# A change to a kernel

A Trainium2 kernel in raw Bass. Each change is traced through the code before it is run; then its result is given, and at the end why.

## The kernel

This version passes the check below. Parts that the changes do not touch are left out, as marked.

~~~python
from contextlib import ExitStack
import numpy as np
import concourse.bass as bass
from concourse import mybir
F32 = mybir.dt.float32
BF16 = mybir.dt.bfloat16
F32R = mybir.dt.float32r
ALU = mybir.AluOpType
ACT = mybir.ActivationFunctionType
AX = mybir.AxisListType
P = 128
D = 256
DC = D // P
T = 1024
KT = T // P
BANK = 512
EPS = 1e-5
FAR = -1e30
def wait(engine, sem, value):
    if not isinstance(value, int) or value > 0:
        engine.wait_ge(sem, value)
def tile_stats(nc, X, STATS, t):
    nc.vector.bn_stats(STATS[:, t, :], X[:, t, :])
def ln_scales(nc, STATS, MEAN, RS, tag, loads=None, consts=None):
    with ExitStack() as ctx:
        VE, DM, SD, R0, R1 = (STATS[:, :, i] for i in (0, 3, 1, 4, 2))
        var_ready = ctx.enter_context(nc.semaphore(f"var_ready_{tag}"))
        sd_ready = ctx.enter_context(nc.semaphore(f"sd_ready_{tag}"))
        with nc.Block() as block:
# ... lines 30 to 38 left out
            def _(dve):
                nc.vector.tensor_tensor(MEAN[:, :], STATS[:, :, 1], STATS[:, :, 4], ALU.add)
                nc.vector.tensor_tensor(DM, STATS[:, :, 1], STATS[:, :, 4], ALU.subtract)
# ... lines 42 to 61 left out
            def _(act):
                act.wait_ge(var_ready, 1)
                nc.scalar.activation(SD, VE, ACT.Sqrt).then_inc(sd_ready, 1)
class DenseParts:
    COLS = 64
    SLOTS = 6
    def __init__(self, nc, ctx, Wg, Wu):
        self.nc = nc
        self.weights = Wg, Wu
        self.FB = Wg.shape[1] // P
        self.DOWN = 8
        self.UNITS = self.DOWN + 2 * self.FB
        self.scratch = nc.dram_tensor("dense_scratch", [self.UNITS, P, 2, DC, P], F32).ap()
        self.pieces = [(i, f, c, h) for i in range(2) for f in range(self.FB) for c in range(DC)
                       for h in range(P // self.COLS)]
        self.raw_in = ctx.enter_context(nc.semaphore("dense_raw_in"))
        self.high_made = ctx.enter_context(nc.semaphore("dense_high_made"))
        self.low_made = ctx.enter_context(nc.semaphore("dense_low_made"))
        self.stored = ctx.enter_context(nc.semaphore("dense_stored"))
# ... lines 81 to 97 stand in the diff
                       parts[:, :, :].bitcast(F32)).then_inc(self.stored, 16)
def causal_attention(nc, x, X, STATS, MEAN, RS, B, Wq, Wk, Wv, ident, dense):
    H, HS = Wq.shape[0], Wq.shape[2]
    HH = H // 2
    HV = HS + 1
    G = 4
    NPAIR = HH // 2
    PARTS_Q = (0, 0, 1)
    PARTS_K = (0, 1, 0)
    KR = len(PARTS_Q) * HS
    KW = 62
    KM = KW + 2
    SCALE = 1.0 / float(np.sqrt(D))
    NS = 2 * B
    MAXB = [((4, 0),), ((0, 0), (4, 1)), ((5, 0),), ((1, 0), (5, 1)), ((6, 0),), ((2, 0),), ((7, 0),), ((6, 1),),
            ((3, 0),), ((7, 1),)]
    GROUPS = [(g, c, kt) for g in range(2) for c in range(2) for kt in range(4 * (c + 1))]
    NG = len(GROUPS)
# ... lines 116 to 137 left out
    def pair_load(pair):
        parts = MAXB[pair[0][4]]
        return 0.48 + len(parts) * width(*parts[0]) / BANK
    def step(n):
        pieces = []
        for i in range(NG * n, NG * (n + 1)):
            pieces += [("s", i, 0), ("s", i, 1)]
            if i >= LAG:
                pieces.append(("v", i - LAG))
                if GROUPS[(i - LAG) % NG][2] == 0 and i > LAG:
                    pieces.append(("o", phase(i - LAG) - 1))
# ... lines 149 to 151 left out
        for units, at in ((ahead[:-4], turns), (ahead[-4:], projected), (value_units(n + 1), weighed)):
            first, last = at or (0, 0)
            spread += [(first + (last - first) * k / (len(units) - 1), unit) for k, unit in enumerate(units)]
# ... lines 155 to 157 left out
        whole = sum(pe_time(u) for u in pieces if u[0] in "sv")
        rest, spent = [], 0.0
        for u in pieces:
# ... lines 161 to 166 left out
        units = (maxima(0, 1)[EARLY:] if n == 0 else []) + maxima(n + 1, 0) + maxima(n + 1, 1)
        pairs = [units[k:k + 2] for k in range(0, len(units), 2)]
# ... lines 169 to 186 left out
    EARLY = 12
# ... lines 188 to 197 left out
    MASKED = [i for i in range(NG * NS) if GROUPS[i % NG][2] // 4 == GROUPS[i % NG][1]]
    with ExitStack() as ctx:
        def sb(name, shape, dt=F32):
            return ctx.enter_context(nc.sbuf_tensor(name, shape, dt))
        def sem(name):
            return ctx.enter_context(nc.semaphore(name))
        wq = sb("wq_sb", [P, DC, 2, HS, HH])
        wk = sb("wk_sb", [P, DC, 2, HS, HH])
        wv = sb("wv_sb", [P, DC, H, HS])
        IH = sb("ident_halves", [P, 2, P], BF16)
        MH = sb("mask_halves", [P, P], BF16)
        XT = sb("xnT", [P, DC, T])
        V = sb("values", [P, 2, KT, HH * HV + 32 - HV])
        QS = sb("q_stack", [P, 2, NPAIR, T], F32R)
        KS = sb("k_stack", [P, 2, NPAIR, T], F32R)
        PT = sb("probsT", [P, NPT, G, BANK])
        PC = sb("split_parts", [P, 3, 2, BANK], F32R)
        XN = sb("xn", [P, 2, D])
        M2 = sb("maxima", [P, HH, 2 * KT])
        NM = sb("row_max", [P, 2, G * KT])
# ... lines 218 to 226 stand in the diff
        ST = [ctx.enter_context(nc.psum_tensor(f"scoresT{i}", [P, 2, BANK], F32)) for i in range(2)]
        PV = ctx.enter_context(nc.psum_tensor("pv", [P, BANK], F32))
        stack_d = nc.dram_tensor("stack_scratch", [2, 2, KR, HH, T], F32).ap()
        max_d = nc.dram_tensor("max_scratch", [2, 2, 2, G * KT, P], F32).ap()
        x_in = sem("x0_in")
        later_in = [sem(f"x{b}_in") for b in range(1, B)]
        var_ready = sem("var_ready_a0")
        sd_ready = sem("sd_ready_a0")
        weights_in = sem("weights_in")
        weights_turned = sem("weights_turned")
        values_filled = sem("values_filled")
        rows_filled = [sem(f"rows_filled{hf}") for hf in range(2)]
# ... lines 239 to 262 left out
        def load_batch(queue, b, signal, parts=1):
            n = KT // parts
            for i in range(parts):
# ... lines 266 to 269 left out
        def _(sp):
            def store_parts(n, units=range(4)):
                if n >= 2 and 0 in units:
                    for g in range(2):
                        sp.wait_ge(stacks_in[n % 2][g], 16 * 4 * (n // 2))
                for u in units:
                    side, c = divmod(u, 2)
# ... lines 277 to 332 left out
        def _(pool):
# ... lines 334 to 345 left out
                                    base=0, pattern=[[-1, P]], channel_multiplier=1).then_inc(masks_made, 1)
            for h in range(2):
                nc.gpsimd.affine_select(out=IH[:, h, :], in_=IH[:, h, :], compare_op=ALU.not_equal, fill=1.0,
                                        base=64 * h, pattern=[[-1, P]], channel_multiplier=1).then_inc(masks_made, 1)
            pool.wait_ge(values_filled, 1)
            pool.wait_ge(masks_made, 3)
            pool.dma_start(MH[64:P, :], MH[0:64, :]).then_inc(halves_copied, 16)
            pool.dma_start(IH[64:P, :, :], IH[0:64, :, :]).then_inc(halves_copied, 16)
            fill_rows(1)
            for k, i in enumerate(MASKED):
                pool.wait_ge(probs_ready, 2 * i + 2)
                at = first_query(*GROUPS[i % NG][1:])
# ... lines 358 to 367 stand in the diff
                if k >= 3:
                    pe.wait_ge(freed[BY_ACT[k - 3]], NFREE[k - 3])
            def turn_x(k, n, t):
                pe.wait_ge(xn_ready, KT * (n // 2) + t + 1)
                bank_free(k)
                for c in range(DC):
                    mm = nc.tensor.transpose(F[k % 3][:, c * P:(c + 1) * P], XN[:, t % 2, c * P:(c + 1) * P], ident[:, :])
                mm.then_inc(front_done, 1)
            def values(k, n, q):
                bank_free(k)
                hf = n % 2
                for t in range(4):
# ... lines 380 to 383 left out
            def project(k, n, u):
                side, q = divmod(u, 2)
# ... lines 386 to 417 left out
            def turn_maxima(k, n, g):
                pe.wait_ge(rowmax_ready, 2 * n + g + 1)
                bank_free(k)
                nc.tensor.transpose(F[k % 3][0:G * KT, 0:P], NM[:, g, :], ident[:, :]).then_inc(front_done, 1)
# ... lines 422 to 427 left out
            front = {"x": turn_x, "w": values, "p": project, "m": score_rows, "t": turn_maxima, "o": turn_out}
            def scores(i, pr):
# ... lines 430 to 433 left out
                wait(pe, probs_ready, 2 * i + pr - 1)
# ... lines 435 to 442 left out
            def weigh(i):
                n, (g, c, kt) = i // NG, GROUPS[i % NG]
                if i in MASKED:
                    pe.wait_ge(masked, MASKED.index(i) + 1)
                else:
                    pe.wait_ge(probs_ready, 2 * i + 2)
                if kt == 0:
                    wait(pe, out_ready, phase(i))
# ... lines 451 to 456 left out
            for unit in ORDER:
# ... lines 458 to 461 left out
                else:
                    front[unit[0]](KF[unit], *unit[1:])
        @block.scalar
        def _(act):
            def copy_out(ph):
# ... lines 467 to 469 left out
                nc.scalar.activation(OS[:, ph % 2, :], PV[:, :], ACT.Copy).then_inc(out_ready, 1)
            def turn_x(k, n, t):
                act.wait_ge(front_done, k + 1)
                nc.scalar.activation(XT[:, :, t * P:(t + 1) * P], F[k % 3][:, 0:D].rearrange("p (c t) -> p c t", c=DC),
                                     ACT.Copy).then_inc(freed[True], 1)
            def values(k, n, q):
# ... lines 476 to 480 left out
                nc.scalar.activation(V[:, n % 2, 4 * q:4 * q + 4, 0:HH * HV].rearrange("p t (h d) -> p t h d", h=HH)[:, :, :, 0:HS],
                                     F[k % 3][:, :].rearrange("p (t h d) -> p t h d", t=4, h=HH), ACT.Copy)\
                  .then_inc(freed[True], 1)
            def project(k, n, u):
                at, uses = (4 * n + u) % 3, (4 * n + u) // 3
                wait(act, parts_stored[at], 16 * 3 * uses)
                act.wait_ge(front_done, k + 1)
                nc.scalar.activation(PC[:, at, 0, :], F[k % 3][:, :], ACT.Copy).then_inc(rounded, 1)
            def exponential(i, pr):
                g, c, kt = GROUPS[i % NG]
                at = first_query(c, kt)
                act.wait_ge(scores_ready, 2 * i + pr + 1)
                if pr == 0:
                    wait(act, pv_done, i - NPT + 1)
                nc.scalar.activation(PT[:, i % NPT, 2 * pr:2 * pr + 2, at:BANK], ST[pr][:, :, at:BANK], ACT.Exp,
                                     scale=SCALE).then_inc(probs_ready, 1)
                if pr == 1 and i in HIGH_AT:
                    dense.high_part(act, RAW, PARTS, HIGH_AT[i])
                if pr == 1 and kt == 1 and i >= NG // 6:
                    if phase(i) - 1 == LN_AT + 1:
                        deviations(2)
                    copy_out(phase(i) - 1)
            def deviations(i):
# ... lines 504 to 510 stand in the diff
                for c in range(DC):
                    nc.scalar.activation(turned[:, c], raw[:, c], ACT.Copy).then_inc(weights_turned, 1)
            front = {"x": turn_x, "w": values, "p": project}
            for unit in ORDER:
                if unit[0] == "s":
                    exponential(*unit[1:])
                elif unit[0] in front:
                    front[unit[0]](KF[unit], *unit[1:])
                if unit == ("p", 1, 2):
                    deviations(1)
            copy_out(4 * NS - 1)
        @block.vector
        def _(dve):
# ... lines 524 to 527 left out
            def ln_begin(i):
# ... lines 529 to 533 left out
                nc.vector.tensor_tensor(dm, S[:, :, 1], S[:, :, 4], ALU.subtract)
# ... lines 535 to 562 left out
            def norm(b, t):
                at = KT * b + t
                nc.vector.tensor_scalar(XN[:, t % 2, :], X[:, at, :], MEAN[:, at:at + 1], RS[:, at:at + 1],
                                        ALU.subtract, ALU.mult).then_inc(xn_ready, 1)
# ... lines 567 to 573 left out
            def project(k, n, u):
                dve.wait_ge(rounded, SPLITS.index(("p", n, u)) + 1)
                at = (4 * n + u) % 3
                nc.vector.tensor_tensor(PC[:, at, 1, :], F[k % 3][:, :], PC[:, at, 0, :].bitcast(F32), ALU.subtract)\
                  .then_inc(freed[False], 1)
            def row_max(k, n, g, pr, i, e):
                h = G * g + 2 * pr + e
                w, parts = width(*MAXB[i][0]), len(MAXB[i])
# ... lines 582 to 584 left out
                nc.vector.tensor_reduce(dst, F[k % 3][:, 0:parts * w].rearrange("p (a k) -> p a k", a=parts), AX.X, ALU.max)\
                  .then_inc(freed[False], 1)
                if (pr, i, e) == (1, len(MAXB) - 1, 1):
                    dve.drain()
                    both = M2[:, G * g:G * (g + 1), :].rearrange("p h (t c) -> p h t c", c=2)
                    nc.vector.tensor_tensor(NM[:, g, :].rearrange("p (h t) -> p h t", h=G), both[:, :, :, 0],
                                            both[:, :, :, 1], ALU.max).then_inc(rowmax_ready, 1)
            def turn_maxima(k, n, g):
                wait(dve, maxp_stored, 16 * (2 * n + g))
# ... lines 594 to 597 left out
                nc.vector.scalar_tensor_tensor(out=MP[:, 1, :], in0=turned, scalar=-1.0, in1=MP[:, 0, :].bitcast(F32),
                                               op0=ALU.mult, op1=ALU.subtract).then_inc(freed[False], 1)
                dve.drain()
                dve.sem_inc(maxp_ready, 1)
            def add_out(k, ph):
                n, g, c = ph // 4, ph // 2 % 2, ph % 2
                b, hf = divmod(n, 2)
# ... lines 605 to 619 left out
            front = {"x": turn_x, "p": project, "m": row_max, "t": turn_maxima, "o": add_out}
            for unit in FRONT:
                if unit[0] in front:
                    front[unit[0]](KF[unit], *unit[1:])
# ... lines 624 to 635 left out
def expert_weights(nc, WQ, KY, DN, loaded, MT, DP, WQT, KB, ident, later_loads, dense):
    NK, _, H, KD = KY.shape
# ... lines 638 to 643 left out
    with ExitStack() as ctx:
        PS = [ctx.enter_context(nc.psum_tensor(f"prep{i}", [P, BANK], F32)) for i in range(4)]
        filled = ctx.enter_context(nc.semaphore("prep_filled"))
        copied_dve = ctx.enter_context(nc.semaphore("prep_copied_dve"))
        copied_act = ctx.enter_context(nc.semaphore("prep_copied_act"))
        high = ctx.enter_context(nc.semaphore("prep_high"))
        zeroed = ctx.enter_context(nc.semaphore("prep_zeroed"))
        with nc.Block() as block:
            @block.sync
            def _(sp):
                later_loads(sp)
                for b in range(NB):
                    sp.wait_ge(copied_dve, copies(NC + b))
                    sp.dma_start(dense.scratch[b], DP[:, b, :, :, :].bitcast(F32)).then_inc(dense.down_stored, 16)
# ... lines 658 to 693 left out
            def _(dve):
# ... lines 695 to 707 left out
                for b in range(NB):
                    dve.wait_ge(high, b + 1)
                    ps = PS[(NC + b) % 4]
                    nc.vector.tensor_tensor(DP[:, b, 1, :, :], ps[:, 0:D].rearrange("p (c e) -> p c e", c=DC),
                                            DP[:, b, 0, :, :].bitcast(F32), ALU.subtract).then_inc(copied_dve, 1)
                for c in range(DC):
                    dve.wait_ge(high, NB + c + 1)
                    ps = PS[(NC + NB + c) % 4]
                    nc.vector.tensor_tensor(MT[:, 1, c, :], ps[:, :], MT[:, 0, c, :].bitcast(F32), ALU.subtract)\
                      .then_inc(copied_dve, 1)
            @block.scalar
            def _(act):
                act.wait_ge(zeroed, 1)
                for n in range(1, NC, 2):
                    act.wait_ge(filled, n + 1)
                    ps = PS[n % 4]
                    if n < NP:
                        s, r = PAIRS[n]
                        op = nc.scalar.activation(WQT[:, s, r, :], ps[:, 0:D], ACT.Copy)
                    else:
                        s, r = PAIRS[n - NP]
                        nc.scalar.activation(KB[0:KD, s, r, 0:NK], ps[0:KD, 0:NK], ACT.Copy)
                        op = nc.scalar.activation(KB[KD:P, s, r, NK:P], ps[KD:P, 0:NK], ACT.Copy)
                    op.then_inc(copied_act, 1)
                for b in range(NB):
                    act.wait_ge(filled, NC + b + 1)
                    ps = PS[(NC + b) % 4]
                    nc.scalar.activation(DP[:, b, 0, :, :], ps[:, 0:D].rearrange("p (c e) -> p c e", c=DC), ACT.Copy)\
                      .then_inc(high, 1)
                for c in range(DC):
                    act.wait_ge(filled, NC + NB + c + 1)
                    nc.scalar.activation(MT[:, 0, c, :], PS[(NC + NB + c) % 4][:, :], ACT.Copy).then_inc(high, 1)
def expert_ffn(nc, X, STATS, MEAN, RS, B, Wg, bg, Wu, bu, Wd, bd, Wq, keys, down, up, ident, dense_w):
    H, NK, _, KD = keys.shape
# ... lines 742 to 746 left out
    TT = 4
    TM = TT * P
    NM = B * KT // TT
    TOPK = 8
    ND = NB + FB
    with ExitStack() as ctx:
        def sb(name, shape, dt=F32):
            return ctx.enter_context(nc.sbuf_tensor(name, shape, dt))
        def sem(name):
            return ctx.enter_context(nc.semaphore(name))
# ... lines 757 to 806 left out
        R = [ctx.enter_context(nc.psum_tensor(f"dense{i}", [P, BANK], F32)) for i in range(4)]
# ... lines 808 to 819 left out
        td_ready = sem("td_ready")
        e8_ready = sem("e8_ready")
        rz_ready = sem("rz_ready")
        a_ready = sem("a_ready")
        e_ready = sem("e_ready")
        masked = sem("pairs_masked")
        s_begun = sem("s_begun")
        summed = sem("pairs_summed")
        s_ready = sem("s_ready")
        st_done = sem("st_done")
        w_ready = sem("w_ready")
        out_done = sem("out_done")
# ... lines 832 to 838 stand in the diff
        SILUS_AFTER.update({8 + f: range(NB + f, NB + f + 2) for f in range(0, FB, 2)})
        HIDDEN_AFTER = {8 + f: range(f, f + 2) for f in range(0, FB, 2)}
        def ring(m):
            units = []
# ... lines 843 to 849 stand in the diff
            def product_done(u):
                m, n = divmod(u, UNITS)
                f, is_up = divmod(n - NB, 2)
                if n < NB:
                    sp.wait_ge(dg_done, ND * m + n + 1)
                elif is_up:
                    sp.wait_ge(u_done, FB * m + f + 1)
                else:
                    sp.wait_ge(dg_done, ND * m + NB + f + 1)
            for u in range(UNITS * NM):
                if u == 0:
                    sp.wait_ge(dense_w.down_stored, 16 * NB)
                if u == NB:
                    sp.wait_ge(dense_w.stored, 16 * len(dense_w.pieces))
# ... lines 864 to 868 left out
        def _(pe):
# ... lines 870 to 874 left out
            def similarities(bank, m, t):
                pe.wait_ge(x_split, TT * m + t + 1)
                for c in range(DC):
                    for i, (a, b) in enumerate(PARTS):
# ... lines 879 to 893 left out
            def ring_unit(m, j):
                units = ring(m)
                if j < 2:
                    pe.wait_ge(dg_free, ND * (m + 1) - 1 + j)
                else:
                    consumed(units[j - 2])
                kind, n, t, a = units[j]
                if kind == "w":
                    turn_weights(R[j % 2], n, t, a)
                elif kind == "x":
                    turn_xn(R[j % 2], n, t)
                else:
                    similarities(R[j % 2], n, t)
            def dense_unit(bank, m, n):
                u = UNITS * m + n
                pe.wait_ge(slot_in[u % SLOTS], 16 * (u // SLOTS + 1))
                for c in range(DC):
                    for i, (a, b) in enumerate(PARTS):
# ... lines 912 to 914 left out
            def dense(m):
                pe.wait_ge(x_split, TT * (m + 1))
                for e in range(NB):
# ... lines 918 to 921 left out
                    elif e < 4:
                        wait(pe, out_free, TT * (m - 1) + e + 1)
                    else:
                        pe.wait_ge(dg_free, ND * m + e - 3)
                    dense_unit(R[e % 4], m, e).then_inc(dg_done, 1)
                for f in range(FB):
                    pe.wait_ge(dg_free, ND * m + (5 + f if f < 2 else NB + f - 1))
                    dense_unit(R[f % 2], m, NB + 2 * f).then_inc(dg_done, 1)
# ... lines 930 to 933 left out
                    dense_unit(R[2 + f % 2], m, NB + 2 * f + 1).then_inc(u_done, 1)
            def mlp_out(m, t):
# ... lines 936 to 939 left out
                for f in range(FB):
                    nc.tensor.matmul(R[2 + t % 2][:, 0:D], HT[:, f, t * P:(t + 1) * P], wd[:, f, :],
                                     start=(f == 0), stop=False)
            def experts_out(m, t):
                pe.wait_ge(w_ready, 2 * (TT * m + t + 1))
                for e in range(NB):
                    mm = nc.tensor.matmul(R[2 + t % 2][:, 0:D], SD[:, e, t * P:(t + 1) * P], UP[:, e, :],
                                          start=False, stop=(e == NB - 1))
                mm.then_inc(out_done, 1)
            def outputs(m):
                per = len(ring(m)) // TT
                for t in range(TT):
                    ring_unit(m, per * t)
                    ring_unit(m, per * t + 1)
                    mlp_out(m, t)
                    for j in range(2, per):
# ... lines 956 to 964 stand in the diff
            for m in range(NM):
                dense(m)
                outputs(m)
        @block.gpsimd
        def _(pool):
            def pair_sums(m):
                for t in range(TT):
                    pool.wait_ge(sims_copied, TT * m + t + 1)
                    for h in range(H):
                        k = H * (TT * m + t) + h
                        if (t, h) == (0, H - 2):
                            pool.wait_ge(td_ready, m + 1)
                        wait(pool, masked, k - H + 1)
# ... lines 978 to 981 left out
            def add_bias(m):
                pool.wait_ge(xn_ready, TT * (m + 1))
                xs = X[:, TT * m:TT * (m + 1), :]
                nc.gpsimd.tensor_tensor(xs, xs, bdr[:, :].unsqueeze(1).to_broadcast([P, TT, D]), ALU.add).then_inc(biased, 1)
            pair_sums(0)
            pool.wait_ge(weights_in, ALL_IN)
            for m in range(NM):
                add_bias(m)
                if m + 1 < NM:
                    pair_sums(m + 1)
        @block.scalar
        def _(act):
            def copy_front(bank, m, kind, t):
                act.wait_ge(front_done, front_at(m, kind, t))
                if kind == 0:
                    nc.scalar.activation(XT[:, m % 2, 0, :, t * P:(t + 1) * P],
                                         bank[:, 0:D].rearrange("p (c t) -> p c t", c=DC), ACT.Copy)\
                      .then_inc(x_high, 1)
                else:
                    if m >= 2:
                        act.wait_ge(a_ready, H * TT * (m - 1))
                        act.wait_ge(td_ready, m - 1)
                    nc.scalar.activation(SM[:, m % 2, t, :, :, :], bank[:, :], ACT.Copy).then_inc(sims_copied, 1)
            def silu(m, n):
                act.wait_ge(dg_done, ND * m + n + 1)
                if n < NB:
                    nc.scalar.activation(SD[:, n, :], R[n % 4][:, :], ACT.Silu).then_inc(dg_free, 1)
                else:
                    f = n - NB
                    wait(act, h_done, FB * m + f - 1)
                    nc.scalar.activation(GS[:, f % 2, :], R[f % 2][:, :], ACT.Silu, bias=bgc[:, f:f + 1])\
# ... lines 1013 to 1016 left out
            def exp_pairs(m, t, h):
                T = TT * m + t
                act.wait_ge(a_ready, H * T + h + 1)
                if h < 2:
                    wait(act, summed, 3 * (T - 1) + h + 2)
# ... lines 1022 to 1026 left out
                   .then_inc(e_ready, 1)
                if h == 1:
                    act.wait_ge(masked, H * T + 1)
                    act.wait_ge(rz_ready, m + 1)
                    wait(act, st_done, 2 * (TT * (m - 1) + t + 1))
                    nc.scalar.activation(S[:, t, :], E[0][:, :], ACT.Copy, scale=RZ[:, H * t:H * t + 1])\
                       .then_inc(s_begun, 1)
            def exp_top(m):
                act.wait_ge(td_ready, m + 1)
                nc.scalar.activation(TD[:, :, :], TD[:, :, :], ACT.Exp).then_inc(e8_ready, 1)
            def copies(m, kind, t):
                for j, (k, n, tile, _) in enumerate(ring(m)):
# ... lines 1039 to 1045 stand in the diff
                exp_pairs(0, k // H, k % H)
                for n in SILUS_AFTER.get(k, ()):
                    silu(0, n)
            for m in range(NM):
                for t in range(TT):
# ... lines 1051 to 1057 stand in the diff
                if m + 1 < NM:
                    silus(m + 1)
        @block.vector
        def _(dve):
            def norm(m, t):
                if t == 3:
                    dve.wait_ge(front_done, front_at(m, 0, 0))
                elif m:
                    dve.wait_ge(front_done, front_at(m - 1, 0, t or 3))
                at = TT * m + t
                nc.vector.tensor_scalar(XN[:, t % 3, :], X[:, at, :], MEAN[:, at:at + 1], RS[:, at:at + 1],
                                        ALU.subtract, ALU.mult).then_inc(xn_ready, 1)
            def split(bank, m, t):
                dve.wait_ge(x_high, TT * m + t + 1)
                x = XT[:, m % 2, :, :, t * P:(t + 1) * P]
                nc.vector.tensor_tensor(x[:, 1], bank[:, 0:D].rearrange("p (c t) -> p c t", c=DC), x[:, 0].bitcast(F32),
                                        ALU.subtract).then_inc(x_split, 1)
            def top_sims(m, t):
                wait(dve, masked, H * TT * m)
                dve.wait_ge(sims_copied, TT * m + t + 1)
                for s in range(2):
                    for h in range(H):
                        nc.vector.max(TOP[:, s, H * t + h, :], SM[:, m % 2, t, s, h, :])
# ... lines 1081 to 1089 left out
            def less_max(m):
                dve.drain()
                nc.vector.tensor_scalar(NMX[:, :], T8[:, :, 0], -1.0, None, ALU.mult)
                nc.vector.tensor_tensor(TD[:, :, :], T8[:, :, :], T8[:, :, 0:1].to_broadcast([P, TT * H, TOPK]), ALU.subtract)
                dve.drain()
                dve.sem_inc(td_ready, 1)
            def hidden(m, f):
                dve.wait_ge(u_done, FB * m + f + 1)
                dve.wait_ge(dg_free, ND * m + NB + f + 1)
                nc.vector.scalar_tensor_tensor(out=HT[:, f, :], in0=R[2 + f % 2][:, :], scalar=buc[:, f:f + 1],
# ... lines 1100 to 1131 left out
            def weigh(m, t, a):
# ... lines 1133 to 1136 left out
                nc.vector.tensor_tensor(part, R[j % 2][:, :].rearrange("p (e t) -> p e t", e=4), part, ALU.mult)\
                  .then_inc(w_ready, 1)
            def add(m, t):
# ... lines 1140 to 1142 left out
                nc.vector.tensor_tensor(X[:, TT * m + t, :], X[:, TT * m + t, :], R[2 + t % 2][:, 0:D], ALU.add)\
# ... lines 1144 to 1148 left out
            def first_half(m):
                tops = m + 1 < NM
                for t in range(TT) if tops else ():
                    top_sims(m + 1, t)
                for f in range(FB):
# ... lines 1154 to 1162 left out
                    if m + 2 < NM and f >= FB - 3:
                        norm(m + 2, f - (FB - 3))
            def second_half(m):
                more = m + 1 < NM
                if more:
                    top_sum(m + 1)
                for t in range(TT):
                    if m or t:
                        weigh(m, t, 0)
                        weigh(m, t, 1)
                    if t:
                        add(m, t - 1)
                    if t == 1 and m + 2 < NM:
# ... lines 1176 to 1184 stand in the diff
                    rest_to_last(m + 1)
                else:
                    add(m, TT - 1)
                    stats(m)
            for t in range(3):
                norm(0, t)
            for t in range(TT):
                split(R[t % 2], 0, t)
                if t == 0:
# ... lines 1194 to 1203 stand in the diff
                top_pairs(0, t)
            less_max(0)
            for t in range(3):
                norm(2, t)
            dve.wait_ge(weights_in, ALL_IN)
            top_sum(0)
            for k in range(TT * H):
                choose_head(0, k // H, k % H)
                for f in HIDDEN_AFTER.get(k, ()):
                    hidden(0, f)
            rest_to_last(0)
            for a in range(2):
                weigh(0, 0, a)
            for t in range(TT):
                top_sims(1, t)
# ... lines 1219 to 1223 left out
            for m in range(1, NM):
# ... lines 1225 to 1232 left out
def rotary_attention(nc, X, STATS, MEAN, RS, B, Wq, Wk, Wv, Wo, cos_d, sin_d, ident, later):
# ... lines 1234 to 1236 left out
    GROUPS = [(4 * g, 4) for g in range(NT // 4 - 1)] + [(NT - 4, 2), (NT - 2, 1), (NT - 1, 1)]
# ... lines 1238 to 1241 left out
    FRONT_AT = {0: [("x", 0), ("x", 1)], 2: [("k", 0), ("q", 0)], 3: [("v", 0)],
# ... lines 1243 to 1245 left out
    def front_units(n):
        b, t = divmod(n, KT)
        units = [("v", 0, t)] if n < 2 else []
        if b + 1 < B:
            units = units + [(kind, b + 1, i) for kind, i in FRONT_AT.get(t, [])]
        return units
# ... lines 1252 to 1263 left out
    with ExitStack() as ctx:
        def sb(name, shape, dt=F32):
            return ctx.enter_context(nc.sbuf_tensor(name, shape, dt))
        def sem(name):
            return ctx.enter_context(nc.semaphore(name))
        RAW = sb("w_raw", [P, 4, D])
# ... lines 1270 to 1286 left out
        R = [ctx.enter_context(nc.psum_tensor(f"ring1_{i}", [P, BANK], F32)) for i in range(3)]
# ... lines 1288 to 1313 left out
        def loads(sp):
            for i, w in enumerate((Wq, Wk, Wv)):
                sp.dma_start(RAW[0:HD, i, :], w).then_inc(w_in[i], 16)
            sp.dma_start(RAW[:, 3, :].rearrange("p (a h) -> p a h", a=2), Wo.rearrange("(a p) h -> p a h", p=P))\
# ... lines 1318 to 1322 left out
        def bank_of(unit):
            return R[PLACE[unit] % 3]
# ... lines 1325 to 1337 left out
        def _(pe):
# ... lines 1339 to 1380 left out
            def front(unit):
                if unit[0] == "x":
                    turn_x(unit)
                elif unit[0] == "v":
                    values(unit)
                else:
                    project(unit)
            def scores(n):
                b, t = divmod(n, KT)
                pe.wait_ge(rope_ready, r_count("q", b, t // 4))
                wait(pe, exp_done, n - 1)
# ... lines 1392 to 1404 left out
            def weighted_values(g):
# ... lines 1406 to 1409 left out
                wait(pe, ot_ready, g)
# ... lines 1411 to 1424 left out
            for i in range(4):
                pe.wait_ge(w_in[i], 16)
                wait(pe, w_ready, i - 1)
                for c in range(DC):
                    mm = nc.tensor.transpose(R[i % 2][:, c * P:(c + 1) * P], RAW[:, i, c * P:(c + 1) * P], ident[:, :])
                mm.then_inc(w_done, 1)
            for kind, i in FRONT_FIRST:
                front((kind, 0, i))
            for n in range(STEPS):
# ... lines 1434 to 1437 left out
                for unit in front_units(n):
                    front(unit)
# ... lines 1440 to 1464 left out
        def _(act):
            def swap(kind, b, i):
# ... lines 1467 to 1469 left out
                wait(act, rope_ready, n - 2)
                nc.scalar.activation(SW[0:half, n % 2, :], bank[half:HD, :], ACT.Copy).then_inc(sw_ready, 1)
                nc.scalar.activation(SW[half:HD, n % 2, :], bank[0:half, :], ACT.Copy).then_inc(sw_ready, 1)
            def exps(n):
                act.wait_ge(max_ready, n + 1)
                wait(act, t_done, 2 * (n - 1))
                nc.scalar.activation(PQ[:, n % 2, :], SC[n % 2][:, :], ACT.Exp, bias=NMX[:, n % 2:n % 2 + 1],
                                     accum_out=ZS[:, n % KT:n % KT + 1]).then_inc(exp_done, 1)
            def keep_turned(unit):
# ... lines 1479 to 1482 left out
                wait(act, pv_done, g - 1)
                nc.scalar.activation(PT[:, g % 2, 4 * i:4 * i + 4, at * P:(at + 1) * P],
                                     bank_of(unit)[:, :].rearrange("p (k q) -> p k q", k=4), ACT.Copy)\
                  .then_inc(pt_ready, 1)
            def keep_product(g):
                size = GROUPS[g][1]
                act.wait_ge(pv_done, g + 1)
                wait(act, y_done, y_count(GROUPS[g - 2][0] + GROUPS[g - 2][1] - 1) if g >= 2 else 0)
                nc.scalar.activation(OT[:, g % 2, 0:size * P], OP[:, 0:size * P], ACT.Copy).then_inc(ot_ready, 1)
# ... lines 1492 to 1505 left out
        def _(dve):
            def turn_weights(i):
                dve.wait_ge(w_done, i + 1)
                src = R[i % 2][:, 0:D]
# ... lines 1510 to 1516 left out
            def norm(b, i):
                wait(dve, x_done, x_count(b, i) - 2)
                for k in range(2):
                    at = KT * b + 2 * i + k
                    op = nc.vector.tensor_scalar(XN[:, i % 2, k, :], X[:, at, :], MEAN[:, at:at + 1], RS[:, at:at + 1],
                                                 ALU.subtract, ALU.mult)
                op.then_inc(xn_ready, 1)
            def norms_ahead(n):
                b, t = divmod(n + 1, KT)
# ... lines 1526 to 1533 left out
            def cosine(kind, b, i):
                n = r_count(kind, b, i)
                dve.wait_ge(r_done, n)
                wait(dve, rope_ready, n - 2)
# ... lines 1538 to 1543 left out
            def front(unit):
                if unit[0] == "x":
                    keep_x(*unit[1:])
                elif unit[0] == "v":
                    keep_values(*unit[1:])
                else:
                    cosine(*unit)
# ... lines 1551 to 1575 left out
            for kind, i in FRONT_FIRST:
                if (kind, i) == ("k", 0):
                    dve.wait_ge(rot_in, 32)
                front((kind, 0, i))
# ... lines 1580 to 1582 left out
            for n in range(STEPS):
# ... lines 1584 to 1587 left out
                for unit in front_units(n):
                    front(unit)
# ... lines 1590 to 1593 left out
                if n == SPLIT_AT:
                    later.split(dve, W1R)
class MixtureWeights:
    def __init__(self, nc, ctx, Wm, bm, emb, W1, b1, W2, b2, Wo, bo):
        def sb(name, shape, dt=F32):
            return ctx.enter_context(nc.sbuf_tensor(name, shape, dt))
        self.nc = nc
        self.HD, self.E = emb.shape
        self.I = W1.shape[2]
# ... lines 1603 to 1613 left out
        self.zeroed = ctx.enter_context(nc.semaphore("zeroed2"))
        self.weights_in = ctx.enter_context(nc.semaphore("weights2_in"))
        self.rounded = ctx.enter_context(nc.semaphore("w1_rounded"))
    def clear(self):
        self.nc.gpsimd.memset(self.embd[:, :, :], 0.0).then_inc(self.zeroed, 1)
    def load(self, sp, raw):
# ... lines 1620 to 1626 left out
        for j in range(self.G):
            row = slice(self.HD * j, self.HD * (j + 1))
            moves += [(raw[row, :, :], W1.rearrange("e d i -> d e i")), (self.b2c[row, :], b2.rearrange("e o -> o e")),
# ... lines 1630 to 1634 left out
    def split(self, dve, raw):
        low = slice(2 * self.HD, 4 * self.HD)
        dve.wait_ge(self.weights_in, self.all_in)
        self.nc.vector.tensor_copy(self.w1s[:, :, :], raw[:, :, :]).then_inc(self.rounded, 1)
        dve.wait_ge(self.rounded, 1)
        self.nc.vector.tensor_tensor(self.w1s[low, :, :], raw[low, :, :], self.w1s[low, :, :].bitcast(F32), ALU.subtract)
def mixture_ffn(nc, X, STATS, MEAN, RS, B, weights, out, ident):
    HD, E, I, G = weights.HD, weights.E, weights.I, weights.G
    HC = D // P
    H = G * HC
    TT = 4
    TM = TT * P
    NM = B * KT // TT
# ... lines 1648 to 1651 left out
    NG = NU // GE
    with ExitStack() as ctx:
        def sb(name, shape, dt=F32):
            return ctx.enter_context(nc.sbuf_tensor(name, shape, dt))
        def sem(name):
            return ctx.enter_context(nc.semaphore(name))
        wm, wo, w1s, w2, embd = weights.wm, weights.wo, weights.w1s, weights.w2, weights.embd
        bmc, b1c, b2c, bor = weights.bmc, weights.b1c, weights.b2c, weights.bor
# ... lines 1660 to 1705 left out
        FRONT_AT = dict(zip((0, 1, 2, 3, 4, 5, 6, 7, 8, 9, 10, 11, 12, 13, 18, 19, 20, 22), FRONT))
# ... lines 1707 to 1710 left out
        LOAD_AT = {6: (0,), 7: (1,)}
# ... lines 1712 to 1716 left out
        def _(sp):
# ... lines 1718 to 1730 left out
            def spread(m, par, q):
                hc, e = divmod(GE * q, E)
# ... lines 1733 to 1739 left out
            def one_block(m, par, first, last):
                for q in range(NG):
                    spread(m, par, q)
                    if not last:
                        for c in STORE_AT.get(q, ()):
                            store_slices(m + 1, 1 - par, c)
                        for c in LOAD_AT.get(q, ()):
# ... lines 1747 to 1756 left out
            for m in range(NM):
                one_block(m, m % 2, m == 0, m == NM - 1)
            for t in range(TT):
                sp.wait_ge(misc_free, before(NM - 1) + TT + t + 2)
                sp.dma_start(tiles_out[:, TT * (NM - 1) + t, :], X[:, TT * (NM - 1) + t, :]).then_inc(stored, 16)
            sp.wait_ge(stored, 16 * (NM - 1 + TT))
        @block.tensor
        def _(pe):
# ... lines 1765 to 1798 left out
            def hidden(m, par, u, first):
                hc, e = divmod(u, E)
# ... lines 1801 to 1811 left out
            def expert_out(m, u):
                hc, e = divmod(u, E)
# ... lines 1814 to 1821 left out
            front = {"x": turn_x, "h": project, "l": logits, "g": turn_gates}
            def one_block(m, par, first, last):
                k = before(m)
                for u in range(NU):
# ... lines 1826 to 1835 left out
                    if u in FRONT_AT and FRONT_AT[u][0] in ON_PE and not last:
                        part, t = FRONT_AT[u]
                        front[part](m + 1, t, k)
# ... lines 1839 to 1841 left out
            for part, t in FRONT:
                if part in ON_PE:
                    front[part](0, t, k)
                    k += 1
            for m in range(NM):
                k = one_block(m, m % 2, m == 0, m == NM - 1)
            expert_out(NM - 1, NU - 1)
            for t in range(TT):
                output(NM - 1, 1, t, k + t)
        @block.gpsimd
        def _(pool):
            pool.sem_inc(y_added, 1)
            def let_front_pass(m, u):
                m, u = (m, u + 1) if u + 1 < NU else (m + 1, 0)
                if m >= NM - 1 or u not in FRONT_AT:
# ... lines 1857 to 1868 left out
            def sum_up(m, par):
                pool.wait_ge(xn_ready, TT * (m + 1))
                xs = X[:, TT * m:TT * (m + 1), :]
                nc.gpsimd.tensor_tensor(xs, xs, bor[:, :].unsqueeze(1).to_broadcast([P, TT, D]), ALU.add)\
                  .then_inc(biased, 1)
                for u in range(NU):
                    hc, e = divmod(u, E)
# ... lines 1876 to 1884 left out
            for m in range(NM):
                sum_up(m, m % 2)
        @block.scalar
        def _(act):
# ... lines 1889 to 1906 left out
            for m in range(NM):
                one_block(m, m == 0, m == NM - 1)
        @block.vector
        def _(dve):
            dve.sem_inc(misc_free, 1)
            dve.sem_inc(y_ready, 1)
            def norm(m, half, _):
                for t in range(2 * half, 2 * half + 2):
                    nc.vector.tensor_scalar(XN[:, t, :], X[:, TT * m + t, :], MEAN[:, TT * m + t:TT * m + t + 1],
                                            RS[:, TT * m + t:TT * m + t + 1], ALU.subtract, ALU.mult).then_inc(xn_ready, 1)
# ... lines 1917 to 1920 left out
            def project(m, h, k):
                dve.wait_ge(misc_done, k + 1)
                wait(dve, slices_stored[h], 16 * m)
# ... lines 1924 to 1926 left out
            def split(m, h, _):
                dve.drain()
                nc.vector.tensor_tensor(PCH[:, h, 1, :], HX[:, h, :], PCH[:, h, 0, :].bitcast(F32), ALU.subtract)\
                  .then_inc(slices_ready, 1)
# ... lines 1931 to 1940 left out
            def less_max(m, _, __):
                dve.drain()
                ls, m8 = flat(LS[:, :, :, :]), flat(M8[:, :, :, :])
                nc.vector.tensor_tensor(flat(LM[:, :, :, :]), ls, m8[:, :, 0:1].to_broadcast([P, TT * H, E]), ALU.subtract)\
# ... lines 1945 to 1959 left out
            def turn_gates(m, _, k):
                dve.wait_ge(misc_done, k + 1)
                wait(dve, gates_stored, 16 * m)
# ... lines 1963 to 1969 left out
            def gate_unit(m, par, u):
                hc, e = divmod(u, E)
                n = NU * m + u
                dve.wait_ge(o_done, n + 3)
                q, i = divmod(u, GE)
                if i == 0:
                    dve.wait_ge(gate_in[q % GGROUPS], 16 * G * (NG // GGROUPS * m + q // GGROUPS + 1))
                if e:
                    wait(dve, y_added, n)
# ... lines 1979 to 1981 left out
            front = {"n": norm, "x": turn_x, "h": project, "s": split, "l": logits, "m": maxima, "d": less_max,
                     "r": recip, "k": keep, "w": weigh, "g": turn_gates}
            def one_block(m, par, first, last):
                k = before(m)
                for u in range(NU):
# ... lines 1987 to 1993 left out
                    if u in FRONT_AT and not last:
                        part, t = FRONT_AT[u]
                        front[part](m + 1, t, k)
# ... lines 1997 to 1999 left out
            for part, t in FRONT:
                front[part](0, t, k)
                k += part in ON_PE
            for m in range(NM):
                k = one_block(m, m % 2, m == 0, m == NM - 1)
            gate_unit(NM - 1, 1, NU - 1)
            for t in range(TT):
                output(NM - 1, t, k + t)
def make_ident(nc, ident):
    with ExitStack() as ctx:
        zeroed = ctx.enter_context(nc.semaphore("ident_zeroed"))
        made = ctx.enter_context(nc.semaphore("ident_made"))
# ... lines 2012 to 2019 left out
def program(nc, a, out):
    B = a["L0_attn_x"].shape[0]
    NT = B * KT
    with ExitStack() as ctx:
        X = ctx.enter_context(nc.sbuf_tensor("x_tiles", [P, NT, D], F32))
# ... lines 2025 to 2029 left out
        dense = DenseParts(nc, ctx, a["L0_ffn_Wg"], a["L0_ffn_Wu"])
        causal_attention(nc, a["L0_attn_x"], X, STATS, MEAN, RS, B, a["L0_attn_Wq"], a["L0_attn_Wk"],
                         a["L0_attn_Wv"], ident, dense)
        expert_ffn(nc, X, STATS, MEAN, RS, B, *(a["L0_ffn_" + n] for n in (
            "Wg", "bg", "Wu", "bu", "Wd", "bd", "Wq", "keys", "down_embed", "up_embed")), ident, dense)
# ... lines 2035 to 2065 left out
~~~

## The check

Each version is built for the chip and then run in the instruction-level simulator with its race detector on. The run must end, and the outputs must be finite and agree with the reference within bounds. A version can fail by a data race, a semaphore race, a deadlock, NaN or inf, wrong values, a read of memory that it has not written, or a refusal by the build. The simulator fills memory that was never written with NaN and refuses most reads of bytes that still belong to an earlier tile. The race detector takes semaphore waits and drains, with what follows from them, as order. Queue order serves between TensorE's matmuls and transposes, except in the row-tile case below; on another engine it does not order a compute instruction's write after an earlier compute instruction's read, whatever the distance. It also counts as data races, when nothing orders them, two engines on one PSUM bank and 32-partition quadrant, reads included; two matmuls from different row tiles of one tiling mode into one bank and quadrant; and two Pool instructions in which different Q7 cores both read or both write the same 16 partitions, the cores being counted from each operand's start partition. A wait on an engine's compute instruction covers its earlier compute instructions. Most reads of SBUF or PSUM bytes last written under another tensor's name are refused, padding included.

## Change 1, to the kernel above

~~~diff
--- before.py
+++ after.py
@@ -81,17 +81,17 @@
         self.down_stored = ctx.enter_context(nc.semaphore("down_stored"))
     def load_piece(self, pool, raw, k):
         i, f, c, h = self.pieces[k]
-        wait(pool, self.low_made, k)
-        pool.dma_start(raw[:, :], self.weights[i][c * P:(c + 1) * P, f * P + h * self.COLS:f * P + (h + 1) * self.COLS])\
+        wait(pool, self.low_made, k - 1)
+        pool.dma_start(raw[:, k % 2, :], self.weights[i][c * P:(c + 1) * P, f * P + h * self.COLS:f * P + (h + 1) * self.COLS])\
             .then_inc(self.raw_in, 16)
     def high_part(self, act, raw, parts, k):
         act.wait_ge(self.raw_in, 16 * (k + 1))
         wait(act, self.stored, 16 * k)
-        self.nc.scalar.activation(parts[:, 0, :], raw[:, :], ACT.Copy).then_inc(self.high_made, 1)
+        self.nc.scalar.activation(parts[:, 0, :], raw[:, k % 2, :], ACT.Copy).then_inc(self.high_made, 1)
     def low_part(self, pool, raw, parts, k):
         i, f, c, h = self.pieces[k]
         pool.wait_ge(self.high_made, k + 1)
-        self.nc.gpsimd.tensor_tensor(parts[:, 1, :], raw[:, :], parts[:, 0, :].bitcast(F32), ALU.subtract)\
+        self.nc.gpsimd.tensor_tensor(parts[:, 1, :], raw[:, k % 2, :], parts[:, 0, :].bitcast(F32), ALU.subtract)\
             .then_inc(self.low_made, 1)
         pool.wait_ge(self.low_made, k + 1)
         pool.dma_start(self.scratch[self.DOWN + 2 * f + i, :, :, c, h * self.COLS:(h + 1) * self.COLS],
@@ -218,9 +218,13 @@
         MP = sb("max_parts", [G * KT, 2, P], F32R)
         OS = sb("outT", [P, 2, BANK])
         RZ = sb("recip_sum", [P, 4, G])
-        RAW = sb("dense_raw", [P, dense.COLS])
+        RAW = sb("dense_raw", [P, 2, dense.COLS])
         PARTS = sb("dense_pieces", [P, 2, dense.COLS], F32R)
-        EVERY = len(MASKED) // len(dense.pieces)
+        NPC = len(dense.pieces)
+        EVERY = len(MASKED) // NPC
+        LOAD_AT = {EVERY * k: k for k in range(NPC)}
+        HIGH_AT = {MASKED[min(EVERY * k + 6, len(MASKED) - 2 + k // (NPC - 1))]: k for k in range(NPC)}
+        LOW_AT = {min(EVERY * k + 7, len(MASKED) - 2 + k // (NPC - 1)): k for k in range(NPC)}
         WS = [PT[:, 0, i, :].rearrange("p (c f h d) -> p c f d h", c=DC, f=2, h=HH) for i in range(2)]
         ON = OS[:, :, 0:4 * G * HS].rearrange("p a (t j d) -> p a t j d", t=4, j=G)
         F = [ctx.enter_context(nc.psum_tensor(f"front{i}", [P, BANK], F32)) for i in range(3)]
@@ -358,10 +362,10 @@
                 tile = PT[:, i % NPT, :, at:at + P]
                 nc.gpsimd.affine_select(out=tile, in_=tile, compare_op=ALU.is_ge, fill=0.0, base=0,
                                         pattern=[[0, G], [1, P]], channel_multiplier=-1).then_inc(masked, 1)
-                if k // EVERY < len(dense.pieces) and k % EVERY == 0:
-                    dense.load_piece(pool, RAW, k // EVERY)
-                if k // EVERY < len(dense.pieces) and k % EVERY == EVERY - 1:
-                    dense.low_part(pool, RAW, PARTS, k // EVERY)
+                if k in LOW_AT:
+                    dense.low_part(pool, RAW, PARTS, LOW_AT[k])
+                if k in LOAD_AT:
+                    dense.load_piece(pool, RAW, LOAD_AT[k])
         @block.tensor
         def _(pe):
             def bank_free(k):
@@ -504,7 +508,6 @@
                 lo, hi = LN[i]
                 act.wait_ge(var_ready, i + 1)
                 nc.scalar.activation(STATS[:, lo:hi, 1], STATS[:, lo:hi, 0], ACT.Sqrt).then_inc(sd_ready, 1)
-            HIGH_AT = {MASKED[EVERY * k + EVERY - 2]: k for k in range(len(dense.pieces))}
             deviations(0)
             act.wait_ge(weights_in, 16 * 3 * DC)
             for turned, raw in ((wq, WS[0]), (wk, WS[1])):
@@ -832,7 +835,10 @@
         out_free = sem("out_free")
         block = ctx.enter_context(nc.Block())
         def front_at(m, kind, t):
-            return 2 * TT * m + TT * kind + t + 1
+            return 2 * TT * m + 4 * (t // 2) + 2 * kind + t % 2 + 1
+        def front(k):
+            m, i = divmod(k, 2 * TT)
+            return m, i // 2 % 2, 2 * (i // 4) + i % 2
         PARTS = ((0, 0), (0, 1), (1, 0))
         SLOTS, UNITS = dense_w.SLOTS, dense_w.UNITS
         SILUS_AFTER = {3: range(0, 4), 5: range(4, NB)}
@@ -843,7 +849,7 @@
             for t in range(TT):
                 units += [("w", m, t, a) for a in range(2)]
                 if m + 2 < NM:
-                    units += [("xs"[t // 2], m + 2, 2 * (t % 2) + i, 0) for i in range(2)]
+                    units += [("xs"[t % 2], m + 2, 2 * (t // 2) + i, 0) for i in range(2)]
             return units
         @block.sync
         def _(sp):
@@ -956,9 +962,9 @@
                         ring_unit(m, per * t + j)
                     experts_out(m, t)
             for k in range(4 * TT):
-                m, kind, t = k // (2 * TT), k // TT % 2, k % TT
+                m, kind, t = front(k)
                 if k >= 2:
-                    was = (k - 2) // (2 * TT), (k - 2) // TT % 2, (k - 2) % TT
+                    was = front(k - 2)
                     pe.wait_ge(sims_copied if was[1] else x_split, TT * was[0] + was[2] + 1)
                 (turn_xn, similarities)[kind](R[k % 2], m, t)
             pe.wait_ge(weights_in, ALL_IN)
@@ -1039,7 +1045,7 @@
                     if k == kind and j // 4 == t:
                         copy_front(R[j % 2], n, "xs".index(kind), tile)
             for k in range(4 * TT):
-                copy_front(R[k % 2], k // (2 * TT), k // TT % 2, k % TT)
+                copy_front(R[k % 2], *front(k))
             act.wait_ge(weights_in, ALL_IN)
             exp_top(0)
             for k in range(TT * H):
@@ -1051,7 +1057,7 @@
                     if m + 1 < NM and t == 0:
                         exp_top(m + 1)
                     for h in range(H) if m + 1 < NM else ():
-                        if h == H - 1:
+                        if h == 2:
                             copies(m, "x", t)
                         exp_pairs(m + 1, t, h)
                     copies(m, "s", t)
@@ -1176,9 +1182,9 @@
                         norm(m + 2, 3)
                     for h in range(H) if more else ():
                         choose_head(m + 1, t, h)
-                        if h == H - 2 and t < 2 and m + 2 < NM:
-                            split(R[0], m + 2, 2 * t)
-                            split(R[1], m + 2, 2 * t + 1)
+                        if h == 1 and t % 2 == 0 and m + 2 < NM:
+                            split(R[0], m + 2, t)
+                            split(R[1], m + 2, t + 1)
                         if h == H - 2 and t == TT - 1:
                             add(m, t)
                 if more:
@@ -1194,10 +1200,13 @@
                     norm(0, 3)
             for t in range(3):
                 norm(1, t)
-            for t in range(TT):
+            for t in range(2):
                 top_sims(0, t)
             norm(1, 3)
-            for t in range(TT):
+            for t in range(2):
+                split(R[t % 2], 1, t)
+            for t in range(2, TT):
+                top_sims(0, t)
                 split(R[t % 2], 1, t)
             candidates(0)
             for t in range(TT):
~~~

### Trace

1. The diff in order.
- `load_piece`: wait becomes `low_made >= k - 1`; destination becomes `raw[:, k % 2, :]`; still signals `raw_in`.
- `high_part`, `low_part`: read `raw[:, k % 2, :]`; waits unchanged.
- `RAW` grows to `[P, 2, COLS]`; `LOAD_AT`, `HIGH_AT`, `LOW_AT` are defined.
- Pool mask loop: low part first, then load, from those tables; the old `HIGH_AT` in the ACT block goes.
- `front_at` and `front(k)`: front order becomes x0 x1 s0 s1 x2 x3 s2 s3.
- `ring`: kinds alternate by `t % 2`.
- PE and ACT prologues use `front(k)`.
- ACT `copies(m, "x", t)` moves to `h == 2`.
- DVE splits move to `h == 1` with even t; the DVE prologue interleaves `top_sims(0, ·)` with `split(·, 1, ·)`.

2. Space and shapes. `RAW` grows by 64 fp32, 256 bytes per partition, which is small. `raw[:, k % 2, :]` is [P, 64], matching `parts[:, 0, :]`. Pool reads SBUF only, so the operands are legal. Each slot is loaded by its own DMA under the name `dense_raw` before its reader.

3. What is EVERY? Each `n` has 2·2·4 = 16 masked groups, so `MASKED` holds 32B entries. `pieces` has 2·FB·2·2 = 8·FB, so EVERY = 4B // FB. The values of B and FB are not printed. Bounds follow from Pool order: load k sits at index EVERY·k and waits for low part k-2, which sits at EVERY·(k-2)+7. Pool must reach the latter first or at the same index, so 2·EVERY ≥ 7 and EVERY ≥ 4. The clamp `len(MASKED) - 2 + k // (NPC - 1)` acts only if EVERY is below 8, and two slots with the relaxed wait only matter when a load precedes the previous low part, so EVERY under 7. EVERY = 4, as when B = FB, fits both.

4. Tables with EVERY = 4 and, for instance, NPC = 32. Loads at 0, 4, 8, ..., 124. Low parts at 7, 11, ..., 123, then piece 30 at min(127, 126) = 126 and piece 31 at min(131, 127) = 127. High parts at masked index 6, 10, ..., 122, 126, 127. All keys are distinct. Load 2 at index 8 needs `low_made >= 1`, given at 7. High part 31 waits `stored >= 16·31`, from the store after low part 30 at index 126, whose high part precedes it. No cycle here.

5. Can slot reuse race? Load 2 writes slot 0 after `low_made >= 1`; low part 0 waited on high part 0, so both readers of slot 0 are done. `PARTS` stays single: high part k waits `stored >= 16k`, and only one store is in flight at a time. The data side is ordered as long as each `raw_in` wait means what it says.

6. Does it? `act.wait_ge(self.raw_in, 16 * (k + 1))` counts completions of all loads on one semaphore. Before the change, load k+1 waited `low_made >= k + 1`, which follows high part k, which follows load k's landing; one load was in flight at any time. Now load k+1 waits only `low_made >= k`.
First trip: Pool issues load 0 at index 0 and load 1 at index 4, with `wait(pool, self.low_made, 0)`, which is no wait at all. High part 0 comes after exponential 6 and waits for 16. Nothing on Pool between index 0 and index 4 waits for `raw_in`; the mask work waits on `probs_ready` only.
So loads 0 and 1 can both be in flight, and the count 16 can consist of, say, 12 increments of load 0 and 4 of load 1.

7. Does something else order them? Middle trip k = 10: load 10 at index 40, low part 9 at index 43, load 11 at index 44 with `low_made >= 10`. Low part 9 implies high part 9, which implies `raw_in >= 160`, that is loads 0 to 9. It says nothing of load 10. High part 10 waits 176 at masked index 46, after load 11 may be out. Both loads come from the Pool queue, but the Trainium skill's DMA page says completions on the 16 engines are independent, and that two DMAs in flight sharing one semaphore let a wait for the first pass on increments of the second; it asks for one semaphore per in-flight slot. The last trip is the same: load 31 at 124 is issued with piece 30 (index 120) not yet known to have landed. The suspicion stands, for every k below NPC-1.

8. Correction on scope: with EVERY of 7 or more, low part k would run before load k+1 and this overlap would vanish. Step 3 shows that such a value would leave the second slot and, from 8, the clamp without purpose, so overlap is the expected case. Other printed rings, `slot_in[u % SLOTS]`, `parts_stored[at]` and `gate_in[q % GGROUPS]`, hold a semaphore per slot; `raw_in` does not.

9. Front order. `front_at(0, kind, t)` gives x: 1, 2, 5, 6 and s: 3, 4, 7, 8, equal to `front(k)` positions; k parity is t % 2, so the bank is right. PE at k = 2 waits `x_split >= 1`, at k = 4 `sims_copied >= 1`, at k = 12 (x2 of m = 1) `sims_copied >= 5`. On DVE, `split(0, 2)` needs front 5, which needs s0 copied, which needs split 0: done earlier. `norm(1, 0)` waits for front 6, reachable after split 1. `norm(1, 3)` waits front 9, needing `sims_copied >= 3`, after split 2. `split(1, 2)` needs s(1, 0) copied, which needs split(1, 0), placed before it. No cycle.

10. Steady state. The ring places x0 x1 at t = 0 and x2 x3 at t = 2, matching the DVE splits at even t. ACT copies them after exponentials h = 0, 1; `exp_pairs` at h = 1 waits `masked` of head 0, already issued by DVE before its split at h = 1. `copies` picks `j // 4 == t` of the right kind. `consumed`, `pair_sums` and `choose_head` are partly left out; the printed waits agree.

11. Weighing. The reordered front closes. The dense loads leave two DMAs in flight on `raw_in` with an intermediate wait between them, on every schedule the detector considers, and it is met in the first phase. A stale read of slot k % 2 could follow, but the wait itself, which different increments can meet, comes first. The forecast is a semaphore race, its one reservation being the unprinted EVERY.

Verdict before the run: it fails with a semaphore race (chance of passing: 10 in 100).

### Result

The version failed with a semaphore race.

~~~text
SemaphoreRace: Activation (I-12230) waits for semaphore $102 dense_raw_in >= 16, which can be met by Pool (I-772) (incremented it to 16) and also by Pool (I-781) (incremented it to 32): on hardware the wait may pass after either.
~~~

## Trying a fix

Steps 6 and 7 found it: Pool's I-772 and I-781 are loads 0 and 1, and Activation's I-12230 is `high_part` 0 waiting for 16 on the shared `dense_raw_in`. Each slot of `raw` needs its own count, which keeps both loads in flight.

~~~diff
--- before.py
+++ after.py
@@ -75,5 +75,5 @@
         self.pieces = [(i, f, c, h) for i in range(2) for f in range(self.FB) for c in range(DC)
                        for h in range(P // self.COLS)]
-        self.raw_in = ctx.enter_context(nc.semaphore("dense_raw_in"))
+        self.raw_in = [ctx.enter_context(nc.semaphore(f"dense_raw_in{i}")) for i in range(2)]
         self.high_made = ctx.enter_context(nc.semaphore("dense_high_made"))
         self.low_made = ctx.enter_context(nc.semaphore("dense_low_made"))
@@ -84,7 +84,7 @@
         wait(pool, self.low_made, k - 1)
         pool.dma_start(raw[:, k % 2, :], self.weights[i][c * P:(c + 1) * P, f * P + h * self.COLS:f * P + (h + 1) * self.COLS])\
-            .then_inc(self.raw_in, 16)
+            .then_inc(self.raw_in[k % 2], 16)
     def high_part(self, act, raw, parts, k):
-        act.wait_ge(self.raw_in, 16 * (k + 1))
+        act.wait_ge(self.raw_in[k % 2], 16 * (k // 2 + 1))
         wait(act, self.stored, 16 * k)
         self.nc.scalar.activation(parts[:, 0, :], raw[:, k % 2, :], ACT.Copy).then_inc(self.high_made, 1)
~~~

On one slot, load k + 2 is issued only after `low_made >= k + 1`, which follows `high_made >= k + 1` and so the wait for load k. That wait then counts 16 * (k // 2 + 1) increments, all from loads already ordered. The patch takes one more semaphore, held for the whole kernel. The main doubt is the reordered front of `expert_ffn`, partly unprinted, where a second fault could have been hidden. Chance of passing: 84 in 100.

The patched version passed the check.

The pass confirms that a count for each slot removes the race on `dense_raw_in`, and that the reordered front of `expert_ffn`, the forecast's doubt, holds under the check; the patched version was not run on a chip. The patch cures the fault: both slots and two loads in flight stay, and no wait for an earlier load's landing is added. The printed code shows no other place to mend.

## Why change 1 failed

The deciding rule is in the Trainium skill's DMA page: a DMA's 16 increments come from engines that finish independently, and two DMAs in flight on one semaphore can pass the first one's wait early. In the passing kernel `wait(pool, self.low_made, k)` held each load behind the previous low part, so one was in flight. On a chip the shared count could let stale bytes of slot 0 be read (not run).

The trace in hindsight. Step 6 decided it, with step 7 for the later trips; the message confirms the pair at k = 0.

Step 6 slips in "High part 0 comes after exponential 6": 6 is an index into `MASKED`, and `MASKED[6]` is group 10, so high part 0 follows the exponentials of group 10. The argument does not rest on it. Step 7's "that is loads 0 to 9" is also too strong: under its EVERY = 4, load 10 (index 40) can be in flight when high part 9 (masked index 42) waits for 160, so increments of load 10 can help to meet that wait. This is the same fault, and it does not weaken the conclusion. Step 10 rests partly on waits that are left out; the printed lines do not contradict it.

Step 3's EVERY = 4 was inferred, since B and FB are not printed. The result settles that load 1 is issued with load 0 possibly unlanded, as step 8 expected. The patched version keeps the reordered front, so step 9's closing holds under the check.

To carry over. When a change relaxes a wait that kept DMAs apart, as the second slot does here, check whether two can now be in flight on one completion semaphore while a wait on it asks for less than both will add.
